# A change to a kernel

A Trainium2 kernel in raw Bass. Each change is traced through the code before it is run; then its result is given, and at the end why.

## The inputs

The reference program's inputs, by name, type and shape:

~~~text
x: float32 [50000, 128]
src: int32 [25000]
dst: int32 [25000]
edge_attr_32: float32 [25000, 32]
node_vec: float32 [50000]
L0_gnn_mW1: float32 [290, 128]
L0_gnn_mb1: float32 [128]
L0_gnn_mW2: float32 [128, 128]
L0_gnn_mb2: float32 [128]
L0_gnn_uW1: float32 [257, 128]
L0_gnn_ub1: float32 [128]
L0_gnn_uW2: float32 [128, 128]
L0_gnn_ub2: float32 [128]
L0_gnn_ln_gamma: float32 [128]
L0_gnn_ln_beta: float32 [128]
~~~

## The kernel

This version passes the check below. Parts that the changes do not touch are left out, as marked.

~~~python
from contextlib import ExitStack
from itertools import count
import concourse.bass as bass
from concourse import mybir
P = 128
H = 128
EDGE_DIM = 32
NODES = 50000
EDGES = 25000
EPS = 1e-5
E_TILES = 4
E_STEP = E_TILES * P
EDGE_STEPS = -(-EDGES // E_STEP)
EDGES_PAD = EDGE_STEPS * E_STEP
EDGE_PAIRS = -(-EDGE_STEPS // 2)
EDGE_COLS = EDGES_PAD // P
N_TILES = 8
N_STEP = N_TILES * P
NODE_STEPS = -(-NODES // N_STEP)
NODES_PAD = NODE_STEPS * N_STEP
NODE_BLOCKS = NODE_STEPS * N_TILES
ROW = H + 1
FEAT = EDGE_DIM + 2
COORDS = 2 * E_TILES
MSG_ROW = H + 1
WINDOW = 112
SEARCH = 256
PER_LANE = 4
LANES = NODE_BLOCKS // PER_LANE
LANE_EDGES = PER_LANE * E_STEP // N_TILES
SEEN = LANE_EDGES + 2 * SEARCH
MSG_ROWS = EDGES_PAD + P
NO_NODE = NODES_PAD + N_STEP
TABLE_STEPS = -(-(NO_NODE + 1 + P) // N_STEP)
TABLE_ROWS = TABLE_STEPS * N_STEP
DUMMY = TABLE_ROWS - P
RING = 4
EARLY_TILES = 3
NODE_LAG = 4
BEFORE_FLAG = 1
MAGIC = 0x5F3759DF
ROOT_SCALE, ROOT_A, ROOT_B = 0.7233932484367724, (-3.0692141, 2.756387), (-0.65370209, 0.8934843)
C_IDENT, C_LOWER = 0, P
C_BOUND = 2 * P
C_SEARCH = C_BOUND + PER_LANE + 1
C_BASE = C_SEARCH + PER_LANE + 1
C_DUMMY = C_BASE + NODE_BLOCKS
C_COLS = C_DUMMY + 1
WHOLE, EDGES_ONLY, NODES_ONLY = "whole", "edges", "nodes"
def wait(eng, semaphore, count):
    if isinstance(count, int) and count <= 0:
        return
    eng.wait_ge(semaphore, count)
def wait_apart(eng, semaphore, count, passed):
    if isinstance(count, int) and count <= 0:
        return
    eng.wait_ge(semaphore, count)
    eng.sem_inc(passed, 1)
class Step:
    def __init__(self, n, phase, quarter):
        self.n = n
        self.slot = phase % RING
        self.fills4 = quarter + phase // RING
        self.half = phase % 2
        self.fills2 = 2 * quarter + phase // 2
    def pair(self):
        return self.fills2
class Iteration:
    def __init__(self, mode, phase, quarter):
        self.mode = mode
        self.phase, self.quarter = phase, quarter
        self.n = RING * quarter + phase
        self.edges, self.nodes = mode != NODES_ONLY, mode != EDGES_ONLY
        self.lag = NODE_LAG if mode == WHOLE else RING
    def _step(self, shift, steps, present):
        n = self.n + shift
        if not present or (isinstance(n, int) and not 0 <= n < steps):
            return None
        return Step(n, self.phase + shift, self.quarter)
    def edge(self, shift):
        return self._step(shift, EDGE_STEPS, self.edges)
    def node(self, shift):
        return self._step(shift - self.lag, NODE_STEPS, self.nodes)
    def edges_upto(self, shift):
        if not self.edges:
            return EDGE_STEPS
        n = self.n + shift + 1
        return min(max(n, 0), EDGE_STEPS) if isinstance(n, int) else n
    def nodes_upto(self, shift):
        if not self.nodes:
            return 0
        n = self.n - self.lag + shift + 1
        return min(max(n, 0), NODE_STEPS) if isinstance(n, int) else n
    def begins_nodes(self):
        return isinstance(self.n, int) and self.n == (BEFORE_FLAG if self.mode == WHOLE else 0)
    def stats_before(self):
        return self.n + (EDGE_STEPS - 1 if self.mode == NODES_ONLY else 0)
PIPELINES = {WHOLE: (11, 47, NODE_STEPS + NODE_LAG + 2),
             EDGES_ONLY: (8, 44, EDGE_STEPS + 3),
             NODES_ONLY: (8, 48, NODE_STEPS + RING + 2)}
def run_pipeline(eng, mode, body, begin=0):
    first, last, total = PIPELINES[mode]
    for n in range(begin, first):
        body(Iteration(mode, n % RING, n // RING))
    with eng.Fori(first // RING, last // RING) as quarter:
        for phase in range(first % RING, first % RING + RING):
            body(Iteration(mode, phase, quarter))
    for n in range(last, total):
        body(Iteration(mode, n % RING, n // RING))
def gnn_layer(nc, rows, x_steps, ends, dst_all, dst_seen, attr, node_vec, mW1, mb1, mW2, mb2, uW1, ub1, uW2, ub2,
              gamma, beta, consts, iota_row, out):
    f32, bf16, i32 = mybir.dt.float32, mybir.dt.bfloat16, mybir.dt.int32
    ALU, ACT, AX = mybir.AluOpType, mybir.ActivationFunctionType, mybir.AxisListType
# ... lines 114 to 118 left out
    msgs = nc.dram_tensor("msgs", (MSG_ROWS, MSG_ROW), f32, kind="Internal").ap()
    msgs_v = msgs[0:EDGES_PAD, :].rearrange("(s p t) f -> s p t f", p=P, t=E_TILES)
    first_dram = nc.dram_tensor("first_dram", (LANES, PER_LANE), i32, kind="Internal").ap()
    table = nc.dram_tensor("table", (TABLE_ROWS, H), f32, kind="Internal").ap()
# ... lines 123 to 125 left out
    with ctx:
        def sb(name, shape, dt=f32):
            return ctx.enter_context(nc.sbuf_tensor(name, shape, dt))
        def pb(name, shape, dt=f32):
            return ctx.enter_context(nc.psum_tensor(name, shape, dt))
        def sem(name):
            return ctx.enter_context(nc.semaphore(name))
# ... lines 133 to 145 left out
        bias_rows, ones_bf = sb("bias_rows", [P, E_TILES, H], bf16), sb("ones_bf", [P, P], bf16)
        gamma_row, beta_row = sb("gamma_row", [P, 1, H]), sb("beta_row", [P, 1, H])
        b2_col, b2_cols, node_bias = sb("b2_col", [P, 1]), sb("b2_cols", [P, P]), sb("node_bias", [P, 1])
        seen, ones = sb("seen", [LANES, SEEN], i32), sb("ones", [LANES, 2 * SEARCH])
# ... lines 150 to 159 left out
        coords = [sb(f"coords{b}", [COORDS, P]) for b in range(RING)]
        feat_t = [sb(f"feat_t{b}", [P, 2, E_STEP]) for b in range(RING // 2)]
        hidden_e = sb("hidden_e", [P, E_STEP])
        msg = [sb(f"msg{b}", [P, E_TILES, MSG_ROW]) for b in range(RING)]
        x_in = [sb(f"x_in{b}", [P, N_TILES, H]) for b in range(RING)]
        x_beta = [sb(f"x_beta{b}", [P, N_TILES, H]) for b in range(RING)]
        x_norm = [sb(f"x_norm{b}", [P, N_TILES, H]) for b in range(2)]
        h_t = [sb(f"h_t{b}", [P, N_STEP]) for b in range(2)]
        msg_in = [sb(f"msg_in{b}", [P, N_TILES, MSG_ROW]) for b in range(2)]
        iota = sb("iota_sb", [P, N_TILES, P])
        match = [sb(f"match{b}", [P, N_TILES, P]) for b in range(2)]
        hidden_n = sb("hidden_n", [P, N_STEP])
        centred = sb("centred", [P, N_TILES, H])
        y_out = [sb(f"y_out{b}", [P, N_TILES, H]) for b in range(2)]
        NS = 3 * N_TILES
        stats = [sb(f"stats{b}", [P, NS, 3]) for b in range(2)]
        var = sb("var", [P, NS])
        guess, root_a, root_e, root_p, root_q, root_r = (
            sb(n, [P, NS]) for n in ("guess", "root_a", "root_e", "root_p", "root_q", "root_r"))
        rstd = [sb(f"rstd{b}", [P, NS]) for b in range(RING)]
        minus = [sb(f"minus{b}", [P, NS]) for b in range(RING)]
        zeros = sb("zeros", [P, N_TILES, H])
        agg_in = [sb(f"agg_in{b}", [P, N_TILES, H]) for b in range(2)]
        lone_msg, lone_sums, lone_equal = sb("lone_msg", [P, MSG_ROW]), sb("lone_sums", [P, H]), sb("lone_equal", [P, P])
        lone_dst, lone_row = sb("lone_dst", [P, P], i32), sb("lone_row", [P, 1], i32)
        lone_own, lone_upto, lone_repeats = sb("lone_own", [P, 1], i32), sb("lone_upto", [P, 1]), sb("lone_repeats", [P, 1])
        ps_t = pb("ps_t", [P, N_STEP])
        ps_hid = pb("ps_hid", [P, N_STEP])
        ps_upd = pb("ps_upd", [P, N_STEP])
        ps_e = pb("ps_e", [P, E_STEP])
        ps_f = pb("ps_f", [P, E_STEP])
# ... lines 191 to 207 left out
        coord_loaded = [sem(f"coord_loaded{b}") for b in range(2)]
        msg_loaded = [[sem(f"msg_loaded{b}{h}") for h in range(2)] for b in range(2)]
        stored = [sem(f"stored{b}") for b in range(2)]
        dst_copied, ends_norm_ready = sem("dst_copied"), sem("ends_norm_ready")
        ends_transposed, ends_copied = sem("ends_transposed"), sem("ends_copied")
        hidden_e_summed, hidden_e_ready = sem("hidden_e_summed"), sem("hidden_e_ready")
        msg_summed, msg_ready = sem("msg_summed"), sem("msg_ready")
        x_beta_ready, x_norm_ready = sem("x_beta_ready"), sem("x_norm_ready")
        x_transposed, x_copied = sem("x_transposed"), sem("x_copied")
        match_ready, iota_loaded = sem("match_ready"), sem("iota_loaded")
        hidden_n_summed, hidden_n_ready = sem("hidden_n_summed"), sem("hidden_n_ready")
        update_summed, centred_ready, out_ready = sem("update_summed"), sem("centred_ready"), sem("out_ready")
        half_out = sem("half_out")
        ends_stats, x_stats, y_stats = sem("ends_stats"), sem("x_stats"), sem("y_stats")
        stat_ops, rstd_ready = sem("stat_ops"), sem("rstd_ready")
        table_cleared, lone_loaded, lone_equal_ready = sem("table_cleared"), sem("lone_loaded"), sem("lone_equal_ready")
        lone_repeats_ready, lone_row_ready = sem("lone_repeats_ready"), sem("lone_row_ready")
        lone_summed, lone_sums_ready, lone_scattered = sem("lone_summed"), sem("lone_sums_ready"), sem("lone_scattered")
        no_messages = sem("no_messages")
        agg_loaded = [sem(f"agg_loaded{b}") for b in range(2)]
        block = ctx.enter_context(nc.Block())
        def load_flag(eng):
            eng.wait_ge(flag_known, 1)
            return eng.value_load(sorted_near[0:1, 0:1], min_val=0, max_val=1)
        N_FOLD, N_WEIGHTS, N_LATE = 6, 5, 2
        def run_steps(eng, body, scatter=None, after_first=None):
            for n in range(BEFORE_FLAG):
                body(Iteration(EDGES_ONLY, n, 0))
            if after_first:
                after_first()
            flag = load_flag(eng)
            with eng.If(flag > 0):
                run_pipeline(eng, WHOLE, body, BEFORE_FLAG)
            with eng.Else():
                run_pipeline(eng, EDGES_ONLY, body, BEFORE_FLAG)
                if scatter:
                    scatter()
                run_pipeline(eng, NODES_ONLY, body)
        @block.sync
        def _(sp):
            names = count()
            def load_edges(s):
                b = s.slot
                for past in (b, b + 1):
                    wait_apart(sp, gathered[past], s.fills4 * 32 * E_TILES, sp_passed)
                wait_apart(sp, dst_copied, s.n - RING + 2, sp_passed)
                sp.dma_start(end_idx[b // 2][:, :, :, :].rearrange("p s t c -> p (s t c)"), ends_v[s.pair()]).then_inc(edge_loaded[b // 2], 16)
            def load_attr(s):
                b = s.slot
                wait_apart(sp, hidden_e_summed, s.n - RING + 2, sp_passed)
                if isinstance(s.n, int) and s.n == 0:
                    sp.wait_ge(feat_cleared, 1 + RING // 2)
                sp.dma_start(feat_t[b // 2][0:EDGE_DIM, :, :].rearrange("f s e -> f (s e)"), attr_v[s.pair()]).then_inc(attr_loaded[b // 2], 16)
            def move_coords(s):
                b = s.slot
                wait_apart(sp, coords_copied, s.n + 1, sp_passed)
                wait_apart(sp, hidden_e_summed, s.n - RING + 1, sp_passed)
                for side in range(2):
                    sp.dma_start(feat_t[b // 2][EDGE_DIM + side:EDGE_DIM + side + 1, b % 2, :].rearrange("o (t p) -> o t p", p=P),
                                 coords[b][side * E_TILES:(side + 1) * E_TILES, :]).then_inc(coords_moved[b], 16)
            def load_nodes(k):
                b = k.slot
                wait_apart(sp, x_norm_ready, k.n - RING + 1, sp_passed)
                wait_apart(sp, x_beta_ready, k.n - RING + 1, sp_passed)
                sp.dma_start(x_in[b][:, :, :], x_v[k.n]).then_inc(x_loaded[b], 16)
            def store_last(k):
                wait_apart(sp, out_ready, k.n + 1, sp_passed)
                tail = slice(N_TILES // 2, N_TILES)
                sp.dma_start(out_v[k.n][:, tail, :], y_out[k.half][:, tail, :]).then_inc(stored[k.half], 16)
            def body(it):
                soon, k, done, e, own = it.node(1), it.node(0), it.node(-2), it.edge(-2), it.edge(-1)
                def load_ahead():
                    if further := it.node(5):
                        if it.begins_nodes():
                            for n in range(further.n):
                                load_nodes(Step(n, n, 0))
                        load_nodes(further)
                def load_pairs():
                    if (s := it.edge(2)) and s.slot % 2 == 0:
                        load_edges(s)
                    if (s := it.edge(0)) and s.slot % 2 == 0:
                        load_attr(s)
                def store_messages():
                    if not e:
                        return
                    wait_apart(sp, dst_copied, e.n + 1, sp_passed)
                    wait_apart(sp, msg_ready, e.n + 1, sp_passed)
                    sp.dma_start(msgs_v[e.n], msg[e.slot][:, :, :]).then_inc(msg_stored[e.slot], 16)
                def load_row():
                    if not soon:
                        return
                    wait_apart(sp, hidden_n_summed, 2 * soon.n - 2, sp_passed)
                    sp.dma_start(match[soon.half][WINDOW:WINDOW + 1, :, :], coord_v[soon.n]).then_inc(coord_loaded[soon.half], 16)
                def find_windows():
                    if not soon or it.mode != WHOLE:
                        return None
                    if isinstance(soon.n, int) and soon.n == 0:
                        sp.wait_ge(first_loaded, 16)
                        sp.wait_ge(tail_cleared, 16)
                        sp.wait_ge(msg_stored[0], 16)
                    regs = [sp.alloc_register(f"first{next(names)}") for j in range(N_TILES)]
                    sp.load(regs, first_edge[0:1, bass.ds(N_TILES * soon.n, N_TILES)])
                    return [sp.snap(r, donate=True, min_val=0, max_val=EDGES_PAD) for r in regs]
# ... lines 311 to 339 left out
                if done and not it.node(-1):
                    sp.wait_ge(half_out, 1)
                    sp.dma_start(out_v[done.n][:, 0:N_TILES // 2, :], y_out[done.half][:, 0:N_TILES // 2, :]).then_inc(stored[done.half], 16)
                    store_last(done)
            def scatter():
                sp.wait_ge(first_loaded, 16)
                sp.wait_ge(tail_cleared, 16)
                for b in range(RING):
                    sp.wait_ge(msg_stored[b], 16 * len(range(b, EDGE_STEPS, RING)))
                with sp.Fori(0, TABLE_STEPS) as s:
                    sp.dma_start(table_clear[s], zeros[:, :, :]).then_inc(table_cleared, 16)
                with sp.Fori(0, EDGE_COLS) as i:
                    sp.wait_ge(lone_scattered, 16 * i)
                    sp.dma_start(lone_msg[:, :], msgs[bass.ds(P * i, P), :]).then_inc(lone_loaded, 16)
                    sp.dma_start(lone_own[:, :], dst_all.rearrange("(i p o) -> i p o", p=P, o=1)[i]).then_inc(lone_loaded, 16)
                    sp.dma_start(lone_dst[:, :], dst_all.rearrange("(i p) -> i p", p=P)[bass.ds(i, 1), :].broadcast_to([P, P])).then_inc(lone_loaded, 16)
# ... lines 356 to 370 left out
            for b in range(2):
                sp.wait_ge(stored[b], 16 * ((NODE_STEPS + 1 - b) // 2 + (b == (NODE_STEPS - 1) % 2)))
        @block.gpsimd
        def _(pool):
            nc.gpsimd.memset(zeros[:, :, :], 0.0).then_inc(zeros_made, 1)
            def gather(s, t, side, dst):
                nc.gpsimd.indirect_dma_start(
                    out=dst, out_offset=None, in_=rows,
                    in_offset=bass.IndirectOffsetOnAxis(ap=end_idx[s.slot // 2][:, s.slot % 2, t, side:side + 1], axis=0),
                ).then_inc(gathered[s.slot], 16)
            def body(it):
                new = it.edge(0)
                if new:
                    wait_apart(pool, edge_loaded[new.slot // 2], (new.fills4 + 1) * 16, pool_passed)
                    wait_apart(pool, ends_norm_ready, new.n - RING + 1, pool_passed)
                    wait_apart(pool, coords_turned, new.n - RING + 1, pool_passed)
                    for t in range(E_TILES):
                        gather(new, t, 0, ends_in[new.slot][:, 0, t, :])
                        gather(new, t, 1, ends_in[new.slot][:, 1, t, :])
            def scatter():
                pool.wait_ge(table_cleared, 16 * TABLE_STEPS)
                with pool.Fori(0, EDGE_COLS) as i:
                    wait_apart(pool, lone_row_ready, i + 1, pool_passed)
                    wait_apart(pool, lone_sums_ready, i + 1, pool_passed)
                    nc.gpsimd.indirect_dma_start(
                        out=table, out_offset=bass.IndirectOffsetOnAxis(ap=lone_row[:, 0:1], axis=0),
                        in_=lone_sums[:, :], in_offset=None, compute_op=ALU.add,
                    ).then_inc(lone_scattered, 16)
            run_steps(pool, body, scatter)
        @block.tensor
        def _(pe):
            def cols(t):
                return slice(t * P, (t + 1) * P)
# ... lines 404 to 416 left out
            def keep_busy(products):
                for _ in range(products):
                    nc.tensor.matmul(ps_upd[:, 0:E_STEP], ident, const[:, 0:E_STEP], start=True, stop=True)
            keep_busy(2)
            def body(it):
                near, k, own, e = it.node(1), it.node(0), it.edge(-1), it.edge(-2)
                def begin_messages():
                    if not e:
                        return
                    pe.wait_ge(ends_copied, e.n + 1)
                    wait(pe, msg_ready, e.n)
                    nc.tensor.matmul(ps_e[:, :], w_src[:, :], ends_t[:, 0:E_STEP], start=True, stop=False)
                    nc.tensor.matmul(ps_e[:, :], w_dst[:, :], ends_t[:, E_STEP:], start=False, stop=False)
                    pe.wait_ge(attr_loaded[e.slot // 2], (e.fills4 + 1) * 16)
                    pe.wait_ge(coords_moved[e.slot], (e.fills4 + 1) * 32)
                    nc.tensor.matmul(ps_e[:, :], w_feat[:, :], feat_t[e.slot // 2][:, e.slot % 2, :], start=False, stop=True).then_inc(hidden_e_summed, 1)
                def turn_coords():
                    if not own:
                        return
                    pe.wait_ge(gathered[own.slot], (own.fills4 + 1) * 32 * E_TILES)
                    wait(pe, coords_copied, own.n)
                    nc.tensor.transpose(ps_f[0:COORDS, 0:P], ends_in[own.slot][:, :, :, H].rearrange("p s t -> p (s t)"), ident).then_inc(coords_turned, 1)
                def turn_nodes(edges_copied):
                    if not near:
                        return
                    pe.wait_ge(x_norm_ready, near.n + 1)
                    wait(pe, x_copied, near.n)
                    wait(pe, ends_copied, edges_copied)
                    for j in range(N_TILES):
                        last = nc.tensor.transpose(ps_t[:, cols(j)], x_norm[near.half][:, j, :], ident)
                    last.then_inc(x_transposed, 1)
                def end_messages():
                    if not e:
                        return
                    pe.wait_ge(hidden_e_ready, e.n + 1)
                    if isinstance(e.n, int) and e.n == 0:
                        pe.wait_ge(bias_split, 1)
                    nc.tensor.matmul(ps_e[:, :], ones_bf[:, :], bias_rows[:, :, :].rearrange("p t h -> p (t h)"), start=True, stop=False)
                    for t in range(E_TILES):
                        last = nc.tensor.matmul(ps_e[:, cols(t)], hidden_e[:, cols(t)], w_fold[:, :], start=False, stop=t == E_TILES - 1)
                    last.then_inc(msg_summed, 1)
                def turn_ends(nodes_copied):
                    if not own:
                        return
                    pe.wait_ge(ends_norm_ready, own.n + 1)
                    wait(pe, ends_copied, own.n)
                    wait(pe, x_copied, nodes_copied)
                    for t in range(2 * E_TILES):
                        last = nc.tensor.transpose(ps_t[:, cols(t)], ends_norm[own.half][:, t, :], ident)
                    last.then_inc(ends_transposed, 1)
# ... lines 467 to 482 left out
                pe.wait_ge(x_copied, k.n + 1)
                pe.wait_ge(coord_loaded[k.half], 16 * (k.fills2 + 1))
                if isinstance(k.n, int) and k.n == 0:
                    pe.wait_ge(coord_rows_loaded, 32)
                if it.mode == NODES_ONLY:
                    pe.wait_ge(agg_loaded[k.half], 16 * (k.fills2 + 1))
                for half in range(2):
                    tiles = range(half * E_TILES, (half + 1) * E_TILES)
                    bank = slice(half * E_STEP, (half + 1) * E_STEP)
                    wait(pe, hidden_n_ready, 2 * k.n - 1 + half)
                    nc.tensor.matmul(ps_hid[:, bank], w_node[:, :], h_t[k.half][:, bank], start=True, stop=False)
                    pe.wait_ge(match_ready, 2 * k.n + 1 + half)
# ... lines 495 to 502 left out
                for half in range(2):
                    wait(pe, centred_ready, 2 * k.n - 1 + half)
                    pe.wait_ge(hidden_n_ready, 2 * k.n + 1 + half)
                    tiles = range(half * E_TILES, (half + 1) * E_TILES)
                    for j in tiles:
                        nc.tensor.matmul(ps_upd[:, cols(j)], hidden_n[:, cols(j)], w_out[:, :], start=j == tiles[0], stop=False)
                    for j in tiles:
                        last = nc.tensor.matmul(ps_upd[:, cols(j)], h_t[k.half][:, cols(j)], ident, is_transpose=True,
                                                start=False, stop=j == tiles[-1])
                    last.then_inc(update_summed, 1)
            def scatter():
                with pe.Fori(0, EDGE_COLS) as i:
                    pe.wait_ge(lone_equal_ready, i + 1)
                    pe.wait_ge(lone_sums_ready, i)
                    nc.tensor.matmul(ps_f[:, 0:P], lone_equal[:, :], lone_msg[:, 0:H], start=True, stop=True).then_inc(lone_summed, 1)
            run_steps(pe, body, scatter)
        @block.scalar
        def _(act):
# ... lines 521 to 538 left out
            act.wait_ge(weights_multiplied, 1)
            nc.scalar.activation(w_msg_t[:, :], ps_t[:, 0:P], ACT.Copy).then_inc(weights_copied, 1)
            act.wait_ge(weights_multiplied, 2)
            nc.scalar.activation(w_fold[:, :], ps_hid[:, 0:P], ACT.Copy)
            nc.scalar.activation(fold_bias[:, 0, :], ps_hid[:, E_STEP:E_STEP + P], ACT.Copy).then_inc(weights_copied, 1)
            act.wait_ge(node_bias_ready, 1)
            act.wait_ge(weights_loaded, 16 * N_WEIGHTS)
            def body(it):
                later, near, k, own, e = it.node(2), it.node(1), it.node(0), it.edge(-1), it.edge(-2)
                further, done = it.node(5), it.node(-2)
                was = (it.phase - 1) % RING
                def load_nodes():
                    if not further:
                        return
                    act.wait_ge(x_norm_ready, further.n - RING + 1)
                    act.wait_ge(x_beta_ready, further.n - RING + 1)
                    act.dma_start(x_in[further.slot][:, :, :], x_v[further.n]).then_inc(x_loaded[further.slot], 16)
                def store_nodes():
                    if not done:
                        return
                    act.wait_ge(out_ready, done.n + 1)
                    act.dma_start(out_v[done.n], y_out[done.half][:, :, :]).then_inc(stored[done.half], 16)
                def norm(dst, source, c, function=ACT.Identity):
                    return nc.scalar.activation(dst, source, function, bias=minus[was][:, c:c + 1], scale=rstd[was][:, c:c + 1])
                def activate_edges():
                    if not e:
                        return
                    act.wait_ge(hidden_e_summed, e.n + 1)
                    wait(act, msg_summed, e.n)
                    nc.scalar.activation(hidden_e[:, :], ps_e[:, :], ACT.Silu, bias=mb1_col[:, :]).then_inc(hidden_e_ready, 1)
                def copy_coords():
                    if not own:
                        return
                    act.wait_ge(coords_turned, own.n + 1)
                    wait(act, hidden_e_summed, own.n - RING + 1)
                    nc.scalar.activation(coords[own.slot][:, :], ps_f[0:COORDS, 0:P], ACT.Copy).then_inc(coords_copied, 1)
                def copy_nodes():
                    if not near:
                        return
                    act.wait_ge(x_transposed, near.n + 1)
                    wait(act, update_summed, 2 * near.n - 2)
                    nc.scalar.activation(h_t[near.half][:, :], ps_t[:, :], ACT.Identity, bias=b2_col[:, :]).then_inc(x_copied, 1)
                def evict_messages():
                    if not e:
                        return
                    act.wait_ge(msg_summed, e.n + 1)
                    wait(act, msg_stored[e.slot], 16 * e.fills4)
                    nc.scalar.activation(msg[e.slot][:, :, 0:H], ps_e[:, :].rearrange("p (t h) -> p t h", t=E_TILES), ACT.Copy).then_inc(msg_ready, 1)
                def norm_ends(tiles):
                    if not own:
                        return
                    if tiles.start == 0:
                        begin_ends()
                    for c in tiles:
                        last = norm(ends_norm[own.half][:, c, :], ends_in[own.slot][:, c // E_TILES, c % E_TILES, 0:H], c)
                    if tiles.stop == 2 * E_TILES:
                        last.then_inc(ends_norm_ready, 1)
                def begin_ends():
                    act.wait_ge(edge_loaded[own.slot // 2], (own.fills4 + 1) * 16)
                    wait(act, msg_stored[own.slot], 16 * own.fills4)
                    nc.scalar.activation(msg[own.slot][:, :, H:H + 1], end_idx[own.slot // 2][:, own.slot % 2, :, 1:2], ACT.Copy).then_inc(dst_copied, 1)
                    act.wait_ge(rstd_ready, 2 * it.stats_before())
                    act.wait_ge(gathered[own.slot], (own.fills4 + 1) * 32 * E_TILES)
                    wait(act, ends_transposed, own.n - 1)
                def copy_ends():
                    if not own:
                        return
                    act.wait_ge(ends_transposed, own.n + 1)
                    wait(act, hidden_e_summed, own.n)
                    nc.scalar.activation(ends_t[:, :], ps_t[:, :], ACT.Relu).then_inc(ends_copied, 1)
                def norm_nodes():
                    if not later:
                        return
                    act.wait_ge(rstd_ready, 2 * it.stats_before())
                    act.wait_ge(x_loaded[later.slot], 16 * (later.fills4 + 1))
                    wait(act, x_transposed, later.n - 1)
                    for j in range(N_TILES):
                        last = norm(x_norm[later.half][:, j, :], x_in[later.slot][:, j, :], 2 * E_TILES + j, ACT.Relu)
                    last.then_inc(x_norm_ready, 1)
                if not k:
                    activate_edges()
                    copy_coords()
                    if e and isinstance(e.n, int) and e.n == 0:
                        norm_ends(range(2 * E_TILES))
                        evict_messages()
                    else:
                        evict_messages()
                        norm_ends(range(2 * E_TILES))
                    copy_ends()
                    copy_nodes()
                    norm_nodes()
                    if it.node(-1):
                        store_nodes()
                    return
                norm_ends(range(EARLY_TILES))
                activate_edges()
                copy_coords()
                copy_nodes()
                evict_messages()
                norm_ends(range(EARLY_TILES, 2 * E_TILES))
                for half in range(2):
                    bank = slice(half * E_STEP, (half + 1) * E_STEP)
                    act.wait_ge(hidden_n_summed, 2 * k.n + 1 + half)
                    wait(act, update_summed, 2 * k.n - 1 + half)
                    nc.scalar.activation(hidden_n[:, bank], ps_hid[:, bank], ACT.Silu, bias=node_bias[:, :]).then_inc(hidden_n_ready, 1)
                    if half == 0:
                        store_nodes()
                copy_ends()
                load_nodes()
                norm_nodes()
            run_steps(act, body)
        STAT_OPS = 7
        MEAN, SQUARES = 1, 2
        BIAS_AT = 32
        HALF = N_TILES // 2
        X_AT = 2 * E_TILES
        Y_AT = X_AT + N_TILES
        @block.vector
        def _(dve):
            V = nc.vector
            V.memset(w_feat[:, :], 0.0).then_inc(feat_cleared, 1)
            V.memset(worst[:, :], -1.0)
            V.memset(ones[:, 0:SEARCH], 1.0)
# ... lines 662 to 673 left out
            dve.wait_ge(search_ops, 2)
            V.tensor_tensor(first_f[:, :], below[:, :], search_from, ALU.add).then_inc(search_ops, 1)
            V.tensor_reduce(wrong[:, 0:1], step_down[:, :], AX.X, ALU.max)
            V.tensor_reduce(wrong[:, 1:2], below[:, :], AX.X, ALU.max)
# ... lines 678 to 680 left out
            V.tensor_tensor(held[:, :], first_f[:, 1:PER_LANE + 1], first_f[:, 0:PER_LANE], ALU.subtract)
            V.tensor_scalar(limits[:, 1:2], wrong[:, 1:2], -float(2 * SEARCH - 1), None, ALU.add)
            V.tensor_scalar(wrong[:, 2:3], limits[:, 0:1], -1.0, 1.0, ALU.mult, ALU.add).then_inc(search_ops, 1)
            dve.wait_ge(search_ops, 5)
            V.tensor_copy(wrong[:, 1:2], limits[:, 1:2])
            V.tensor_reduce(limits[:, 2:3], held[:, :], AX.X, ALU.max).then_inc(search_ops, 1)
            dve.wait_ge(search_ops, 6)
            V.tensor_scalar(wrong[:, 3:4], limits[:, 2:3], -float(WINDOW), None, ALU.add).then_inc(search_ops, 1)
            dve.wait_ge(search_ops, 7)
            V.tensor_reduce(worst[0:LANES, :], wrong[:, :], AX.X, ALU.max).then_inc(worst_ready, 1)
# ... lines 691 to 697 left out
            dve.wait_ge(weights_multiplied, 2)
            V.tensor_tensor(node_bias[:, :], ub1_col[:, :], ps_upd[:, 0:1], ALU.subtract).then_inc(node_bias_ready, 1)
            dve.wait_ge(weights_copied, 2)
            def split_bias():
# ... lines 702 to 715 left out
                for part in range(3):
                    row = slice(BIAS_AT * part, BIAS_AT * part + 1)
                    last = V.tensor_copy(bias_rows[row, :, :], bias_part[part][row, :, :].broadcast_to([1, E_TILES, H]))
                last.then_inc(bias_split, 1)
            def body(it):
                new = it.edge(0)
                ahead, nxt, later, k, prev, done = it.node(4), it.node(3), it.node(2), it.node(0), it.node(-1), it.node(-2)
                b, was = it.phase % RING, (it.phase - 1) % RING
                own_stats, next_stats = stats[it.phase % 2], stats[(it.phase + 1) % 2]
                def pair_stats(into, c, tiles):
                    return V.bn_stats(into[:, c:c + 2, :].rearrange("p c s -> p (c s)"), tiles.rearrange("p t f -> p f t"))
                def centre(j):
                    if not prev:
                        return
                    if j == 0:
                        dve.wait_ge(y_stats, prev.n + 1)
                        wait(dve, out_ready, prev.n)
                        if isinstance(prev.n, int) and prev.n == 0:
                            dve.wait_ge(late_loaded, 16 * N_LATE)
                    last = V.scalar_tensor_tensor(centred[:, j, :], ps_upd[:, j * P:(j + 1) * P], own_stats[:, Y_AT + j, MEAN:MEAN + 1], gamma_row[:, 0, :],
                                                  ALU.subtract, ALU.mult)
                    if j % HALF == HALF - 1:
                        last.then_inc(centred_ready, 1)
                def match_nodes(half):
                    if not k:
                        return
                    if it.mode == WHOLE:
                        dve.wait_ge(msg_loaded[k.half][half], 16 * HALF * (k.fills2 + 1))
                    if half == 0:
                        wait(dve, hidden_n_summed, 2 * k.n - 2)
                        if isinstance(k.n, int) and k.n == 0:
                            dve.wait_ge(iota_loaded, 16)
                    tiles = slice(half * HALF, (half + 1) * HALF)
                    V.scalar_tensor_tensor(match[k.half][0:WINDOW, tiles, :], iota[0:WINDOW, tiles, :],
                                           const[0:WINDOW, bass.ds(C_BASE + N_TILES * k.n, 1)],
                                           msg_in[k.half][0:WINDOW, tiles, H:H + 1].broadcast_to([WINDOW, HALF, P]),
                                           ALU.add, ALU.is_equal).then_inc(match_ready, 1)
                def finish(j):
                    if not done:
                        return
                    if j == 0:
                        dve.wait_ge(centred_ready, 2 * done.n + 2)
                        dve.wait_ge(rstd_ready, 2 * it.stats_before())
                        dve.wait_ge(x_beta_ready, done.n + 1)
                        wait(dve, stored[done.half], 16 * done.fills2)
                    last = V.scalar_tensor_tensor(y_out[done.half][:, j, :], centred[:, j, :], rstd[was][:, Y_AT + j:Y_AT + j + 1],
                                                  x_beta[done.slot][:, j, :], ALU.mult, ALU.add)
                    if j == HALF - 1 and isinstance(done.n, int) and done.n == NODE_STEPS - 1:
                        last.then_inc(half_out, 1)
                    if j == N_TILES - 1:
                        last.then_inc(out_ready, 1)
                def add_beta(half):
                    if not later:
                        return
                    if half == 0:
                        if k:
                            dve.wait_ge(x_loaded[later.slot], 16 * (later.fills4 + 1))
                        wait(dve, out_ready, later.n - RING + 1)
                        if isinstance(later.n, int) and later.n == 0:
                            dve.wait_ge(late_loaded, 16 * N_LATE)
                    tiles = slice(half * HALF, (half + 1) * HALF)
                    last = V.tensor_tensor(x_beta[later.slot][:, tiles, :], x_in[later.slot][:, tiles, :],
                                           beta_row[:, :, :].broadcast_to([P, HALF, H]), ALU.add)
                    if half == 1:
                        last.then_inc(x_beta_ready, 1)
                def x_stat(n, j, into):
                    if not n:
                        return
                    if j == 0:
                        dve.wait_ge(x_loaded[n.slot], 16 * (n.fills4 + 1))
                    last = pair_stats(into, X_AT + j, x_in[n.slot][:, j:j + 2, :])
                    if j == N_TILES - 2:
                        last.then_inc(x_stats, 1)
                def y_stat(j):
                    if not prev:
                        return
                    if j % HALF == 0:
                        dve.wait_ge(update_summed, 2 * prev.n + 1 + j // HALF)
                    last = pair_stats(own_stats, Y_AT + j, ps_upd[:, j * P:(j + 2) * P].rearrange("p (t f) -> p t f", f=H))
                    if j == N_TILES - 2:
                        last.then_inc(y_stats, 1)
                late = prev and not new and not ahead
                def between(j):
                    if late:
                        centre(j)
                        centre(j + 1)
                    elif k:
                        x_stat(ahead, j, next_stats)
                if late:
                    match_nodes(0)
                    match_nodes(1)
                    for j in range(N_TILES):
                        finish(j)
                    for j in range(0, N_TILES, 2):
                        y_stat(j)
                else:
                    for j in range(0, N_TILES, 2):
                        y_stat(j)
                        finish(j)
                        finish(j + 1)
                    match_nodes(0)
                    match_nodes(1)
                    for j in range(N_TILES):
                        centre(j)
                if nxt and it.begins_nodes():
                    for j in range(0, N_TILES, 2):
                        x_stat(nxt, j, own_stats)
                if new:
                    dve.wait_ge(gathered[new.slot], (new.fills4 + 1) * 32 * E_TILES)
                    for c in range(0, 2 * E_TILES, 2):
                        side, t = divmod(c, E_TILES)
                        last = pair_stats(own_stats, c, ends_in[new.slot][:, side, t:t + 2, 0:H])
                    last.then_inc(ends_stats, 1)
                if not (new or nxt or prev):
                    for j in range(0, N_TILES, 2):
                        x_stat(ahead, j, next_stats)
                    add_beta(0)
                    add_beta(1)
                    return
                base = it.stats_before() * STAT_OPS
                lo = 0 if new else X_AT if nxt else Y_AT
                hi = Y_AT + N_TILES if prev else Y_AT if nxt else X_AT
                at = slice(lo, hi)
                if new:
                    dve.wait_ge(ends_stats, new.n + 1)
                if nxt:
                    dve.wait_ge(x_stats, nxt.n + 1)
                wait(dve, rstd_ready, 2 * it.stats_before())
                if late:
                    dve.wait_ge(y_stats, prev.n + 1)
                V.tensor_scalar(var[:, at], own_stats[:, at, SQUARES], 1.0 / H, EPS, ALU.mult, ALU.add).then_inc(stat_ops, 1)
                between(0)
                dve.wait_ge(stat_ops, base + 1)
                V.tensor_scalar(guess[:, at].bitcast(i32), var[:, at].bitcast(i32), -0.5, MAGIC, ALU.mult, ALU.add).then_inc(stat_ops, 1)
                between(2)
                dve.wait_ge(stat_ops, base + 2)
                V.scalar_tensor_tensor(root_a[:, at], guess[:, at], ROOT_SCALE, guess[:, at], ALU.mult, ALU.mult).then_inc(stat_ops, 1)
                between(4)
                dve.wait_ge(stat_ops, base + 3)
                V.tensor_tensor(root_e[:, at], root_a[:, at], var[:, at], ALU.mult).then_inc(stat_ops, 1)
                between(6)
                dve.wait_ge(stat_ops, base + 4)
                V.scalar_tensor_tensor(root_p[:, at], root_e[:, at], ROOT_A[0], root_e[:, at], ALU.add, ALU.mult).then_inc(stat_ops, 1)
                V.scalar_tensor_tensor(root_q[:, at], root_e[:, at], ROOT_B[0], root_e[:, at], ALU.add, ALU.mult).then_inc(stat_ops, 1)
                dve.wait_ge(stat_ops, base + 5)
                V.scalar_tensor_tensor(root_r[:, at], root_p[:, at], ROOT_A[1], guess[:, at], ALU.add, ALU.mult).then_inc(stat_ops, 1)
                if k:
                    add_beta(0)
                dve.wait_ge(stat_ops, base + 7)
                wait(dve, ends_norm_ready, it.edges_upto(-RING))
                wait(dve, x_norm_ready, it.nodes_upto(-1))
                V.scalar_tensor_tensor(rstd[b][:, at], root_q[:, at], ROOT_B[1], root_r[:, at], ALU.add, ALU.mult).then_inc(rstd_ready, 1)
                if k:
                    add_beta(1)
                dve.wait_ge(rstd_ready, 2 * it.stats_before() + 1)
                V.scalar_tensor_tensor(minus[b][:, at], own_stats[:, at, MEAN], -1.0, rstd[b][:, at], ALU.mult, ALU.mult).then_inc(rstd_ready, 1)
                if not k:
                    add_beta(0)
                    add_beta(1)
                if not (k or late):
                    for j in range(0, N_TILES, 2):
                        x_stat(ahead, j, next_stats)
            def scatter():
                V.memset(msg_in[0][0:WINDOW, :, :], 0.0)
                V.memset(msg_in[1][0:WINDOW, :, :], 0.0).then_inc(no_messages, 1)
                with dve.Fori(0, EDGE_COLS) as i:
                    dve.wait_ge(lone_loaded, 48 * i + 48)
                    V.scalar_tensor_tensor(lone_equal[:, :], lone_dst[:, :], lone_own[:, 0:1], lower, ALU.is_equal, ALU.mult,
                                           accum_out=lone_upto[:, 0:1]).then_inc(lone_equal_ready, 1)
                    dve.wait_ge(lone_equal_ready, i + 1)
                    V.tensor_scalar(lone_repeats[:, :], lone_upto[:, :], -1.0, float(DUMMY + P), ALU.add, ALU.mult).then_inc(lone_repeats_ready, 1)
                    dve.wait_ge(lone_repeats_ready, i + 1)
                    V.scalar_tensor_tensor(lone_row[:, :], lone_repeats[:, :], dummy_row, lone_own[:, :], ALU.min, ALU.max).then_inc(lone_row_ready, 1)
# ... lines 889 to 892 left out
def kernel(x, src, dst, edge_attr_32, node_vec, L0_gnn_mW1, L0_gnn_mb1, L0_gnn_mW2, L0_gnn_mb2, L0_gnn_uW1,
# ... lines 894 to 904 left out
    x_pad[:NODES] = x
    x_steps = x_pad.reshape(NODE_STEPS, N_TILES, P, H).transpose(0, 2, 1, 3).reshape(NODE_STEPS * P, N_TILES * H)
    ends = np.full((2 * EDGE_PAIRS * E_STEP, 2), NODES, src.dtype)
    ends[:EDGES, 0] = src
# ... lines 909 to 934 left out
    args = [nc.dram_tensor(n, a.shape, mybir.dt.from_np(a.dtype), kind="ExternalInput").ap() for n, a in arrays.items()]
    out = nc.dram_tensor("out", (NODE_STEPS * P, N_TILES * H), mybir.dt.float32, kind="ExternalOutput").ap()
# ... lines 937 to 941 left out
~~~

## The check

Each version is built for the chip and then run in the instruction-level simulator with its race detector on. The run must end, and the outputs must be finite and agree with the reference within bounds. A version can fail by a data race, a semaphore race, a deadlock, NaN or inf, wrong values, a read of memory that it has not written, or a refusal by the build. The simulator fills memory that was never written with NaN and refuses most reads of bytes that still belong to an earlier tile.

## Change 1, to the kernel above

~~~diff
--- before.py
+++ after.py
@@ -37,6 +37,7 @@
 RING = 4
 EARLY_TILES = 3
 NODE_LAG = 4
+N_APART = 3
 BEFORE_FLAG = 1
 MAGIC = 0x5F3759DF
 ROOT_SCALE, ROOT_A, ROOT_B = 0.7233932484367724, (-3.0692141, 2.756387), (-0.65370209, 0.8934843)
@@ -93,6 +94,13 @@
         return min(max(n, 0), NODE_STEPS) if isinstance(n, int) else n
     def begins_nodes(self):
         return isinstance(self.n, int) and self.n == (BEFORE_FLAG if self.mode == WHOLE else 0)
+    def late(self):
+        return bool(self.node(-1)) and not self.edge(0) and not self.node(4)
+    def scaled_apart(self):
+        done = self.node(-2)
+        if not done or not isinstance(done.n, int) or done.n < NODE_STEPS - N_APART:
+            return range(0)
+        return range(N_TILES // 2 if done.n == NODE_STEPS - 1 else 0, N_TILES)
     def stats_before(self):
         return self.n + (EDGE_STEPS - 1 if self.mode == NODES_ONLY else 0)
 PIPELINES = {WHOLE: (11, 47, NODE_STEPS + NODE_LAG + 2),
@@ -169,7 +177,7 @@
         iota = sb("iota_sb", [P, N_TILES, P])
         match = [sb(f"match{b}", [P, N_TILES, P]) for b in range(2)]
         hidden_n = sb("hidden_n", [P, N_STEP])
-        centred = sb("centred", [P, N_TILES, H])
+        centred = [sb(f"centred{b}", [P, N_TILES, H]) for b in range(2)]
         y_out = [sb(f"y_out{b}", [P, N_TILES, H]) for b in range(2)]
         NS = 3 * N_TILES
         stats = [sb(f"stats{b}", [P, NS, 3]) for b in range(2)]
@@ -217,7 +225,7 @@
         match_ready, iota_loaded = sem("match_ready"), sem("iota_loaded")
         hidden_n_summed, hidden_n_ready = sem("hidden_n_summed"), sem("hidden_n_ready")
         update_summed, centred_ready, out_ready = sem("update_summed"), sem("centred_ready"), sem("out_ready")
-        half_out = sem("half_out")
+        half_out, scaled = sem("half_out"), sem("scaled")
         ends_stats, x_stats, y_stats = sem("ends_stats"), sem("x_stats"), sem("y_stats")
         stat_ops, rstd_ready = sem("stat_ops"), sem("rstd_ready")
         table_cleared, lone_loaded, lone_equal_ready = sem("table_cleared"), sem("lone_loaded"), sem("lone_equal_ready")
@@ -558,6 +566,17 @@
                         return
                     act.wait_ge(out_ready, done.n + 1)
                     act.dma_start(out_v[done.n], y_out[done.half][:, :, :]).then_inc(stored[done.half], 16)
+                def scale_centred():
+                    tiles = it.scaled_apart()
+                    if not tiles:
+                        return
+                    act.wait_ge(centred_ready, 2 * done.n + 2)
+                    act.wait_ge(rstd_ready, 2 * it.stats_before() - 1)
+                    act.wait_ge(stored[done.half], 16 * done.fills2)
+                    for j in tiles:
+                        last = nc.scalar.activation(y_out[done.half][:, j, :], centred[done.half][:, j, :], ACT.Copy,
+                                                    scale=rstd[was][:, 2 * E_TILES + N_TILES + j:2 * E_TILES + N_TILES + j + 1])
+                    last.then_inc(scaled, 1)
                 def norm(dst, source, c, function=ACT.Identity):
                     return nc.scalar.activation(dst, source, function, bias=minus[was][:, c:c + 1], scale=rstd[was][:, c:c + 1])
                 def activate_edges():
@@ -615,6 +634,7 @@
                     for j in range(N_TILES):
                         last = norm(x_norm[later.half][:, j, :], x_in[later.slot][:, j, :], 2 * E_TILES + j, ACT.Relu)
                     last.then_inc(x_norm_ready, 1)
+                scale_centred()
                 if not k:
                     activate_edges()
                     copy_coords()
@@ -641,11 +661,13 @@
                     act.wait_ge(hidden_n_summed, 2 * k.n + 1 + half)
                     wait(act, update_summed, 2 * k.n - 1 + half)
                     nc.scalar.activation(hidden_n[:, bank], ps_hid[:, bank], ACT.Silu, bias=node_bias[:, :]).then_inc(hidden_n_ready, 1)
-                    if half == 0:
+                    if half == 0 and not it.late():
                         store_nodes()
                 copy_ends()
                 load_nodes()
                 norm_nodes()
+                if it.late():
+                    store_nodes()
             run_steps(act, body)
         STAT_OPS = 7
         MEAN, SQUARES = 1, 2
@@ -729,10 +751,10 @@
                         return
                     if j == 0:
                         dve.wait_ge(y_stats, prev.n + 1)
-                        wait(dve, out_ready, prev.n)
+                        wait(dve, out_ready, prev.n - 1)
                         if isinstance(prev.n, int) and prev.n == 0:
                             dve.wait_ge(late_loaded, 16 * N_LATE)
-                    last = V.scalar_tensor_tensor(centred[:, j, :], ps_upd[:, j * P:(j + 1) * P], own_stats[:, Y_AT + j, MEAN:MEAN + 1], gamma_row[:, 0, :],
+                    last = V.scalar_tensor_tensor(centred[prev.half][:, j, :], ps_upd[:, j * P:(j + 1) * P], own_stats[:, Y_AT + j, MEAN:MEAN + 1], gamma_row[:, 0, :],
                                                   ALU.subtract, ALU.mult)
                     if j % HALF == HALF - 1:
                         last.then_inc(centred_ready, 1)
@@ -758,7 +780,18 @@
                         dve.wait_ge(rstd_ready, 2 * it.stats_before())
                         dve.wait_ge(x_beta_ready, done.n + 1)
                         wait(dve, stored[done.half], 16 * done.fills2)
-                    last = V.scalar_tensor_tensor(y_out[done.half][:, j, :], centred[:, j, :], rstd[was][:, Y_AT + j:Y_AT + j + 1],
+                    apart = it.scaled_apart()
+                    if j in apart:
+                        if j == apart.start:
+                            dve.wait_ge(scaled, done.n - (NODE_STEPS - N_APART) + 1)
+                        if j % HALF:
+                            return
+                        tiles = slice(j, j + HALF)
+                        last = V.tensor_tensor(y_out[done.half][:, tiles, :], y_out[done.half][:, tiles, :], x_beta[done.slot][:, tiles, :], ALU.add)
+                        if j == HALF:
+                            last.then_inc(out_ready, 1)
+                        return
+                    last = V.scalar_tensor_tensor(y_out[done.half][:, j, :], centred[done.half][:, j, :], rstd[was][:, Y_AT + j:Y_AT + j + 1],
                                                   x_beta[done.slot][:, j, :], ALU.mult, ALU.add)
                     if j == HALF - 1 and isinstance(done.n, int) and done.n == NODE_STEPS - 1:
                         last.then_inc(half_out, 1)
@@ -794,7 +827,7 @@
                     last = pair_stats(own_stats, Y_AT + j, ps_upd[:, j * P:(j + 2) * P].rearrange("p (t f) -> p t f", f=H))
                     if j == N_TILES - 2:
                         last.then_inc(y_stats, 1)
-                late = prev and not new and not ahead
+                late = it.late()
                 def between(j):
                     if late:
                         centre(j)
@@ -803,11 +836,9 @@
                         x_stat(ahead, j, next_stats)
                 if late:
                     match_nodes(0)
-                    match_nodes(1)
-                    for j in range(N_TILES):
-                        finish(j)
                     for j in range(0, N_TILES, 2):
                         y_stat(j)
+                    match_nodes(1)
                 else:
                     for j in range(0, N_TILES, 2):
                         y_stat(j)
@@ -869,6 +900,9 @@
                     add_beta(1)
                 dve.wait_ge(rstd_ready, 2 * it.stats_before() + 1)
                 V.scalar_tensor_tensor(minus[b][:, at], own_stats[:, at, MEAN], -1.0, rstd[b][:, at], ALU.mult, ALU.mult).then_inc(rstd_ready, 1)
+                if late:
+                    for j in range(N_TILES):
+                        finish(j)
                 if not k:
                     add_beta(0)
                     add_beta(1)
~~~

### Trace

1. The diff, hunk by hunk.
 - `N_APART = 3` is new.
 - `Iteration.late()` and `scaled_apart()` are new, and touch no memory.
 - `centred` becomes two buffers of [128, 8, 128] fp32, 4 KiB per partition more.
 - Semaphore `scaled` is new.
 - Scalar: `scale_centred()` reads `centred[done.half]` and `rstd[was]`, writes `y_out[done.half]`, increments `scaled`, and is called first in the body.
 - Scalar: `store_nodes()` moves to the end of late iterations.
 - Vector: `centre` writes `centred[prev.half]`, and its wait relaxes to `out_ready >= prev.n - 1`.
 - Vector: `finish` gets an in-place add for the tiles scaled apart.
 - Vector: in late iterations `match_nodes(1)` follows `y_stat`, and `finish` moves from before the statistics chain to after the `minus` write.

2. Sizes. `EDGE_STEPS = ceil(25000/512) = 49` and `NODE_STEPS = ceil(50000/1024) = 49`. In WHOLE the lag is 4, so at iteration n: `later` = n-2, `k` = n-4, `prev` = n-5, `done` = n-6. NODES_ONLY has the same lag through RING. `late()` needs node n-5 below 49, no edge n and no node n: n = 49..53 in both modes. In EDGES_ONLY `node(-1)` is None, so it is False. The loops are symbolic up to n = 46 (WHOLE) and 47 (NODES_ONLY), so all late iterations are unrolled integers. The new `late` has the same value as the old one.

3. `scaled_apart()`: nodes 46, 47 and 48, at n = 52, 53, 54. The ranges are 0..7, 0..7 and 4..7. `scaled` reaches 1, 2, 3; `finish` waits for `done.n - 46 + 1` = 1, 2, 3. These match.

4. Is the scale operand the right one? `2 * E_TILES + N_TILES + j` = 16 + j = `Y_AT + j`. In WHOLE each iteration up to 53 adds two to `rstd_ready`, so after iteration n-1's rstd write the count is 2n-1, which is what `scale_centred` waits for. For n = 52 that is 103. `stored[done.half] >= 16 * done.fills2`: node 46 gives 16*23, for the 23 stores of nodes 0, 2, ..., 44. This covers the previous use of the `y_out` slot. The ACTIVATE takes a [128,1] scale per partition, which the Trainium skill (ScalarE: Activation LUTs) states the instruction carries; Copy as the function appears elsewhere in the kernel. Whether the builder takes Copy with a pointer scale is not shown, a small doubt.

5. Does double-buffered `centred` stay ordered? `centre` for prev p overwrites what `finish` of p-2 read. `out_ready >= p - 1` means nodes 0..p-2 are finished. For node 48 at n = 53 the wait is 47, reached by finish of 46, which itself waited for `scaled >= 1`; the Scalar read of `centred[0]` is therefore over. No race here.

6. The `finish` increments. For nodes 46 and 47 the add at j = 0 covers tiles 0..3, and the add at j = 4 covers 4..7 and increments `out_ready`. For node 48, j = 0..3 take the old form with `half_out` at j = 3, then j = 4 waits for `scaled >= 3`. Once per node, as before. The Scalar writes to tiles 4..7 do not touch the first half that sync stores.

7. Does the reordered `y_stat` before `match_nodes(1)` block? It needs `update_summed` for prev, whose matches were made in the preceding Vector iteration. Scalar iteration n-1 produces `hidden_n_ready` before its late `store_nodes()`. No circle from this swap, as far as the printed PE lines show.

8. Which waits rested on `finish` being early? Everything between the old place and the new one has to be checked for waits on `out_ready`. In `between`, `centre` waits for `prev.n - 1` = n-6; iteration n-1 finished node n-7, so the count is n-6. It passes, and this is why the wait was relaxed.

9. The other reader of `out_ready` on the same queue is `add_beta`: `wait(dve, out_ready, later.n - RING + 1)`. With `k` present, `add_beta(0)` is issued just before the rstd write, thus before the moved `finish`. Take n = 49:
 - `later.n` = 47, present since 47 < 49; `k.n` = 45, present.
 - The wait is `out_ready >= 47 - 4 + 1` = 44.
 - `out_ready` reaches 44 only with finish of node 43, and `done.n` at n = 49 is exactly 43.
 - At the end of iteration 48 (not late, edge 48 exists) the last finished node is 42, so the count is 43.

10. Could the 44th increment come from anywhere else? Only `finish` increments `out_ready`, on Vector. The old code ran `finish(j)` for all j ahead of the chain in the late branch, so the count stood at 44 by then. Now the loop `if late: for j in range(N_TILES): finish(j)` stands after the `minus` instruction, behind `add_beta(0)` in the same instruction stream. The wait blocks that stream, so node 43's finish is never issued. Relaxing the wait would not be innocent either: `x_beta[3]` serves both node 43 and node 47, a real reuse that the wait protects.

11. Does any branch escape? For a middle trip, n = 30: `later.n` = 28, wait 25, and finish of node 24 was issued earlier in that body; good. n = 48: wait 43, given by finish of 42 early in the body. n = 49 fails in WHOLE. In NODES_ONLY at n = 49 `later`, `k` and `done` are the same nodes, so the same wait of 44 meets a count of 43. Either flag value ends there.

12. What piles up behind it: Scalar's late `store_nodes()` in iteration 49 waits for `out_ready >= 44`, then the other engines starve. The apart-scaling code at n = 52 is never reached.

13. Weighing. The new scale path, its counts and the two `centred` buffers hold up. The moved `finish` makes Vector wait on an increment that it issues only later; this is certain on every schedule and comes at iteration 49, before any of the new Scalar work. The left-out lines do not increment `out_ready` in `finish`'s place as far as printed. The forecast is a deadlock, with a small remainder for a build refusal of the Copy with a pointer scale.

Verdict before the run: it deadlocks (chance of passing: 3 in 100).

### Result

The version deadlocked.

~~~text
DeadlockException: Deadlock detected!
simulate(): machine quiescent with 24 timeline(s) still parked — deadlock:
  Core 0: DVE waits for an instruction of its own.
  The program has branches, so an instruction said to be still to come may never run.
  Core 0: DVE is stuck at I-8683 (TensorTensor, kernel.py:810): out_ready (Sem172) is 43 and must be >= 44. DVE I-8702 (TensorScalarPtr, kernel.py:794) would add 1, but comes 14 instructions after this wait, on the same engine; 18 more instructions would add to it.
  Core 0: SP is stuck at I-1160 (EventSemaphore, just before kernel.py:303): msg_ready (Sem161) is 48 and must be >= 49. ACT I-6402 (Activation, kernel.py:605) would add 1, but comes 6 instructions after I-6393, where ACT is stuck; 17 more instructions would add to it.
  Core 0: ACT is stuck at I-6393 (DMACopy, kernel.py:568): out_ready (Sem17
~~~

## Trying a fix

Steps 9 and 10 found this. `out_ready` is 43 and `add_beta(0)` needs 44; the increment is `finish`'s, 14 instructions later on DVE. In late iterations both halves of `add_beta` must follow `finish`, keeping the `x_beta` wait. The ACT line is cut.

~~~diff
--- before.py
+++ after.py
@@ -891,5 +891,5 @@
                 dve.wait_ge(stat_ops, base + 5)
                 V.scalar_tensor_tensor(root_r[:, at], root_p[:, at], ROOT_A[1], guess[:, at], ALU.add, ALU.mult).then_inc(stat_ops, 1)
-                if k:
+                if k and not late:
                     add_beta(0)
                 dve.wait_ge(stat_ops, base + 7)
@@ -897,5 +897,5 @@
                 wait(dve, x_norm_ready, it.nodes_upto(-1))
                 V.scalar_tensor_tensor(rstd[b][:, at], root_q[:, at], ROOT_B[1], root_r[:, at], ALU.add, ALU.mult).then_inc(rstd_ready, 1)
-                if k:
+                if k and not late:
                     add_beta(1)
                 dve.wait_ge(rstd_ready, 2 * it.stats_before() + 1)
@@ -904,5 +904,5 @@
                     for j in range(N_TILES):
                         finish(j)
-                if not k:
+                if late or not k:
                     add_beta(0)
                     add_beta(1)
~~~

At n = 49 and 50 `finish` now brings `out_ready` to 44 and 45 before `add_beta` waits for them. The `x_beta` slots are still protected, and nodes 47 and 48 are needed only at n = 53 and 54. No buffer or count is added. The scaling at n = 52 to 54 has not been exercised by the run, so a fault in it or behind a left-out line remains the main risk. Chance of passing: 88 in 100.

The patched version passed the check.

The run confirms that the deadlock is gone and that the scaling at n = 52 to 54 passes behind it; the patched version was not run on a chip. The patch cures the fault: the waits in `add_beta` stay, and the added order is what the `x_beta` reuse needs. It gives up, at n = 49 and 50, the place of `add_beta` inside the statistics chain. The printed code shows no other place to mend.

## Why change 1 failed

The rule: one queue cannot pass its own unmet wait, so an increment that only this queue issues must stand ahead of any wait that needs it in the same instruction stream. It comes from the message, which places the missing increment after the wait on the same engine. The PSUM page of the Trainium skill calls VectorE's queue strict FIFO, so a chip would hang too (not run).

Before the change, the late branch ran `finish` for all j ahead of the chain, which protected `add_beta(0)`.

The trace in hindsight. The forecast was right, by the right cause. Steps 9 and 10 decided it, and they hold. Step 12's Scalar wait in `store_nodes()` is also in the message. Step 4's doubt about `ACT.Copy` with a pointer scale is settled for build and simulator: the patched version keeps those lines. Its pass likewise supports steps 5 and 6 there for n = 52 to 54, which the failing run never reached. Step 7 leaned in part on the printed part of the tensor engine's body; that swap also stands in the patched version.

To carry over. When a block that increments a semaphore is moved later in one engine's stream, list every wait on that semaphore between its old and new place, and compute target and count for the iterations that take the moved branch. Check also the waits in between on counts that another engine raises only after its own wait for the moved increment, since these can close a circle too.
